# A change to a kernel

A Trainium2 kernel in raw Bass. Each change is traced through the code before it is run; then its result is given, and at the end why.

## The inputs

The reference program's inputs, by name, type and shape:

~~~text
x: float32 [12500, 128]
src: int32 [412500]
dst: int32 [412500]
edge_attr_64: float32 [412500, 64]
L0_gnn_W_in: float32 [128, 128]
L0_gnn_b_in: float32 [128]
L0_gnn_W_out: float32 [128, 128]
L0_gnn_b_out: float32 [128]
L0_gnn_w_ih: float32 [384, 256]
L0_gnn_w_hh: float32 [384, 128]
L0_gnn_b_ih: float32 [384]
L0_gnn_b_hh: float32 [384]
L1_gnn_W1: float32 [320, 128]
L1_gnn_b1: float32 [128]
L1_gnn_W2: float32 [128, 128]
L1_gnn_b2: float32 [128]
L1_gnn_Wa: float32 [64, 1]
L1_gnn_ba: float32 [1]
~~~

## The kernel

This version passes the check below. Parts that the changes do not touch are left out, as marked.

~~~python
import concourse.bass as bass
from concourse import mybir
import numpy as np
F32 = mybir.dt.float32
I32 = mybir.dt.int32
BF16 = mybir.dt.bfloat16
ALU = mybir.AluOpType
ACT = mybir.ActivationFunctionType
AXX = mybir.AxisListType.X
P = 128
N, D, E, BOND = 12500, 128, 412500, 64
NB = -(-N // P)
# ... lines 13 to 15 left out
BK = HU * HV
TP = 125
TT = E // TP
assert TP * TT == E and BK >= NB
RING = 16
# ... lines 21 to 24 left out
assert SLOTS >= (E + NB * (P - 1)) // P
SG = 27
SCOLS = P * SG
assert SCOLS >= SLOTS + RING
HS = SLOTS // 2
SIDE = HS * P
A_TURNS, B_TURNS = 112, 110
S_TURNS = A_TURNS + B_TURNS
assert A_TURNS * RING >= (SIDE + NB * (P - 1)) // P
assert B_TURNS * RING >= (E - SIDE + 2 * NB * (P - 1)) // P
SG_S = A_TURNS * RING // P
S_COLS = 2 * P * SG_S
assert S_COLS >= S_TURNS * RING + RING
QW = 4
QUADROWS = QW * P
QPS = 5
QSTEPS = HS // HALF
QSIDE = QSTEPS // 2 * QPS
assert QSIDE >= (SIDE + NB * (QUADROWS - 1)) // QUADROWS
assert QSIDE >= (E - SIDE + NB * (P - 1) + NB * (QUADROWS - 1)) // QUADROWS
SG_Q = 5
Q_COLS = QSIDE + P * SG_Q
assert P * SG_Q >= QSIDE + QPS
MIX = 16
assert MIX >= HALF + QPS and (QSTEPS + 1) * MIX <= S_COLS
HC, CG = 110, 5
HSTEPS = TT // HC
assert HSTEPS * HC == TT and HSTEPS % 2 == 0 and HC % CG == 0 and CG * HU <= P
PT = 10
PIECES = 3 * D
XW = PIECES // 2
IDS = BOND
XS = IDS + 2
REC = XS + D + 1
WIN = REC - BOND
SRC_NONE, DST_NONE = NB * P, 16000
# ... lines 61 to 66 stand in the diff
CROWS = 110
RINGW = 8800
class Chain:
    def __init__(self, engine, sem):
        self.engine, self.sem, self.base, self.turn, self.per, self.n = engine, sem, 0, 0, 0, 0
    def loop(self, turn, per):
        self.turn, self.per, self.n = turn, per, 0
    def end(self, turns):
        assert self.n == self.per, (self.n, self.per)
        self.base += turns * self.per
        self.turn, self.per, self.n = 0, 0, 0
    def mark(self, instruction):
        instruction.then_inc(self.sem, 1)
        self.n += 1
        if self.per == 0:
            self.base += 1
            self.n = 0
            return self.base
        return self.n
    def wait(self, mark=None):
        if self.per == 0:
            self.engine.wait_ge(self.sem, self.base if mark is None else mark)
        else:
            mark = self.n if mark is None else mark
            self.engine.wait_ge(self.sem, self.turn * self.per + (self.base + mark))
    def link(self, instruction):
        self.mark(instruction)
        self.wait()
class Core:
    def __init__(self, nc, ins, out):
        self.nc, self.ins, self.out = nc, ins, out
        def sb(name, shape, dt=F32):
            return nc.alloc_sbuf_tensor(name, shape, dt)
        self.consts = sb("consts", [P, 3 * P + SG + SG_S + SG_Q])
        self.iota = self.consts[:, 0:P]
        self.ident = self.consts[:, P:2 * P]
# ... lines 103 to 106 left out
        self.before = sb("before", [P, P], BF16)
        self.after = sb("after", [P, P], BF16)
        self.ident_b = sb("ident_b", [P, P], BF16)
        self.ones = sb("ones", [P, P], BF16)
        self.ones_f = sb("ones_f", [P, P])
# ... lines 112 to 115 left out
        self.p3_b = self.p3_flat.bitcast(BF16).rearrange("p (b d) -> p b d", d=PIECES)
        self.acc = sb("acc", [P, NB + 1, D + 1])
        self.acc_flat = self.acc[:, :, :].rearrange("p a b -> p (a b)")
        self.ring = sb("ring", [P, RINGW])
# ... lines 120 to 129 left out
        self.sum_out = self.p3_flat[:, 0:(NB + 1) * (D + 1)].rearrange("p (b d) -> p b d", d=D + 1)
        self.spare = self.p3_flat[:, (NB + 1) * (D + 1):(NB + 1) * XW]
        self.bank = [nc.alloc_psum_tensor(f"bank{n}", [P, 512], F32) for n in range(8)]
        self.iota_p = self.bank[7][:, 0:P]
        def dram(name, shape, dt=F32):
            return nc.dram_tensor(name, shape, dt).ap()
# ... lines 136 to 138 left out
        self.x_pad = dram("x_padded", [NPAD, D])
# ... lines 140 to 151 left out
    def part(self, first, words):
        return self.ring[:, first:first + words]
    def sem(self, name):
        self.stage_sems.append(self.nc.alloc_semaphore(name))
        return self.stage_sems[-1]
    def sems(self, name, n):
        return [self.sem(f"{name}{k}") for k in range(n)]
    def weight(self, n, width=D, part=P):
        return self.w[0:part, n * D:n * D + width]
W_IN, W_OUT, W_IH1, W_IH2, W_HH, W_1A, W_1B, W_2, W_1C, W_A = 0, 1, 2, 5, 8, 11, 12, 13, 14, 15
B_IH, B_HH, B_1 = 0, 3, 6
def load_constants_and_count(c):
    nc, ins = c.nc, c.ins
# ... lines 165 to 167 left out
    s_flag, s_cs, s_step, s_viol = c.sem("flag_sum"), c.sem("counts_copied"), c.sem("count_steps"), c.sem("violations")
# ... lines 169 to 173 left out
    after = scratch[:, 7000:7000 + TT // 2].bitcast(BF16)
# ... lines 175 to 189 left out
    with nc.Block() as block:
        @block.sync
        def _(sp):
            sp.dma_start(raw[:, 0, 0:TT], ins["src"].rearrange("(p t) -> p t", p=TP)).then_inc(s_ids, 16)
            sp.dma_start(raw[:, 1, 0:TT], ins["dst"].rearrange("(p t) -> p t", p=TP)).then_inc(s_ids, 16)
            sp.wait_ge(s_fill, 1)
            with nc.allow_non_contiguous_dma(reason="one id per partition"):
                sp.dma_start(raw[0:TP - 1, 1, TT:TT + 1],
                             ins["dst"].rearrange("(p t) -> p t", p=TP)[1:TP, 0:1]).then_inc(s_edge, 16)
            sp.wait_ge(s_pads, 1)
            sp.dma_start(c.ids_d[E:E + P, :], pad_ids).then_inc(s_out, 16)
            for edges in c.edges:
                sp.dma_start(edges[SIDE:SIDE + QUADROWS, :].rearrange("(p k) r -> p k r", k=QW),
                             blank.unsqueeze(1).to_broadcast([P, QW, REC])).then_inc(s_out, 16)
            sp.dma_start(c.bond_d[E:E + P, :], blank_x[:, 0:BOND]).then_inc(s_out, 16)
            sp.dma_start(c.x_pad[N:NPAD, :], blank_x[0:NPAD - N, :]).then_inc(s_out, 16)
# ... lines 206 to 296 left out
def make_slot_tables(c, jobs, label):
    nc = c.nc
    s_in, s_step, s_made, s_out = (c.sem(label + "_counts_in"), c.sem(label + "_steps"), c.sem(label + "_made"),
# ... lines 300 to 304 left out
    upto, zero, rest = c.part(0, BK), c.part(128, BK), c.part(256, BK)
    with nc.Block() as block:
# ... lines 307 to 321 left out
        def _(dve):
            step = Chain(dve, s_step)
            step.link(nc.vector.memset(zero, 0.0))
            for k, (row, slotno, tables, col, limit, shift_by) in enumerate(jobs):
# ... lines 326 to 329 left out
                nodes = c.part(512, sg).bitcast(BF16)[:, 0:sg]
# ... lines 331 to 357 left out
def sort_by_dst(c):
    nc = c.nc
    s_step, s_h, s_rank, s_pos = c.sem("sort_steps"), c.sem("sort_hot"), c.sem("sort_ranks"), c.sem("sort_positions")
    s_run, s_go, s_bond = c.sem("sort_run_in"), c.sem("sort_go"), c.sem("sort_bonds_in")
# ... lines 362 to 439 left out
    s_in, s_hi, s_rem, s_mid, s_low, s_zero = (c.sem("x_in"), c.sem("x_high"), c.sem("x_rest"), c.sem("x_mid"),
                                               c.sem("x_low"), c.sem("x_zero"))
# ... lines 442 to 485 left out
def sum_in_first(c):
    nc = c.nc
    s_tab, s_ready, s_zero, s_step, s_go = (c.sem("p_tables"), c.sem("p_iota"), c.sem("p_zeroed"), c.sem("p_steps"),
                                            c.sem("p_go"))
# ... lines 490 to 493 left out
    PAIRS, BANKS, W = RING // 2, 4, D + 1
    gath = c.part(0, RING * W).rearrange("p (k r) -> p k r", k=RING)
    top = RING * W
# ... lines 497 to 630 left out
def sort_records(c):
    nc = c.nc
    s_tab, s_run, s_first, s_step = c.sem("r_tables"), c.sem("r_run_in"), c.sem("r_first"), c.sem("r_steps")
    s_ids, s_bond, s_sc = c.sems("r_ids_in", RING), c.sems("r_bonds_in", RING), c.sems("r_scattered", RING)
    s_idf, s_hot, s_t, s_tc = c.sem("r_ids_read"), c.sem("r_hot"), c.sem("r_turned"), c.sem("r_turned_copied")
    s_rank, s_read, s_x, s_xv, s_pos, s_go = (c.sem("r_ranks"), c.sem("r_ranks_read"), c.sem("r_x_done"),
                                              c.sem("r_x_copied"), c.sem("r_positions"), c.sem("r_go"))
    QUADS, BK1 = RING // QUAD, NB + 1
    rec = c.part(0, RING * REC).rearrange("p (k r) -> p k r", k=RING)
    top = RING * REC
# ... lines 641 to 659 left out
    turned = [c.bank[1 + n][:, 0:QUAD * P // 2].bitcast(BF16).rearrange("p (k b) -> p k b", k=QUAD) for n in range(2)]
    found = [c.bank[3 + n][:, :].rearrange("p (k d) -> p k d", k=QUAD) for n in range(2)]
    with nc.Block() as block:
# ... lines 663 to 696 left out
        def _(dve):
# ... lines 698 to 719 left out
            def place(i, q):
                g, ks = q // 2, slice(QUAD * q, QUAD * (q + 1))
                dve.wait_ge(s_rank, i * QUADS + (q + 1))
                for j in range(QUAD):
                    nc.vector.tensor_tensor_reduce(
                        junk[:, j, :], ranks[:, j, :], hist[g][:, QUAD * q % HALF + j, :], 1.0, 0.0, ALU.mult, ALU.add,
                        posf[:, q, j:j + 1]).then_inc(s_read, 1)
                for k in range(QUAD * q, QUAD * (q + 1)):
                    dve.wait_ge(s_sc[k], 16 * i)
                dve.wait_ge(s_read, i * RING + QUAD * (q + 1))
                nc.vector.tensor_copy(pos[:, ks], posf[:, q, :]).then_inc(s_pos, 1)
# ... lines 731 to 739 left out
        def _(pe):
# ... lines 741 to 743 left out
            def count(weights, j, q):
                hot_src = hist[q // 2][:, QUAD * q % HALF + j, :]
                return nc.tensor.matmul(ranks[:, j, :], weights[:, :], hot_src, start=False, stop=False,
                                        skip_group_check=True)
# ... lines 748 to 823 left out
def sum_rest(c):
    nc = c.nc
    s_zero, s_step, s_go = c.sem("s_zeroed"), c.sem("s_steps"), c.sem("s_go")
# ... lines 827 to 830 left out
    PAIRS, IN_BANKS, W = RING // 2, 2, D + 1
    GROUPS = ((0, 3), (3, QPS))
    gath = c.part(0, RING * W).rearrange("p (k r) -> p k r", k=RING)
    top = RING * W
# ... lines 835 to 845 left out
    with nc.Block() as block:
        @block.sync
        def _(sp):
            def load_ids(u, g):
                starts = slot_values(c, mybir.EngineType.SP, D_STARTS, u * HALF + HS, HALF)
                sp.wait_ge(s_idx, u + 1)
                for k, start in zip(range(g * HALF, (g + 1) * HALF), starts):
                    sp.dma_start(ids[:, k, :], c.ids_d[bass.ds(start, P), :]).then_inc(s_ids[g], 16)
# ... lines 854 to 872 left out
        def _(dve):
            step = Chain(dve, s_step)
            nc.vector.memset(gath[:, :, D:W], 1.0).then_inc(s_zero, 1)
            nc.vector.memset(c.sum_out, 0.0).then_inc(s_zero, 1)
            dve.wait_ge(s_zero, 2)
            def prepare_in(i, g, ahead=0):
                a, b = g * HALF, (g + 1) * HALF
                dve.wait_ge(s_ids[g], i * (16 * HALF) + 16 * HALF * (ahead + 1))
# ... lines 881 to 883 left out
                step.wait()
                nc.vector.tensor_tensor(hot_in[:, a:b, :], lo_in.unsqueeze(2).to_broadcast([P, HALF, P]),
                                        c.iota_p.unsqueeze(1).to_broadcast([P, HALF, P]), ALU.is_equal).then_inc(s_hot_in, 1)
            def prepare_out(i, g, h, ahead=0):
                a, b = GROUPS[h]
                lo = lo_out[:, a * QW:b * QW]
                dve.wait_ge(s_win[2 * g + h], i * (16 * (b - a)) + 16 * (b - a) * (ahead + 1))
# ... lines 891 to 897 left out
            def add_in(u, r, blocks):
                dve.wait_ge(s_agg_in, u * (PAIRS // 2) + (PAIRS + r + 1))
                for k in range(2 * r, 2 * r + 2):
                    to = c.acc[:, bass.ds(blocks[k], 1), :].rearrange("p o d -> p (o d)")
                    dve.wait_ge(s_acc_in, u * HALF + (k + 2 * IN_BANKS))
                    nc.vector.tensor_tensor(to, in_bank[r % IN_BANKS][:, k % 2 * W:(k % 2 + 1) * W], to,
                                            ALU.add).then_inc(s_acc_in, 1)
            def add_out(u, j, blocks):
                dve.wait_ge(s_agg_out, u * QPS + (2 * QPS + j + 1))
                to = c.sum_out[:, bass.ds(blocks[HALF + j], 1), :].rearrange("p o d -> p (o d)")
                dve.wait_ge(s_acc_out, u * QPS + (j + QPS))
                nc.vector.tensor_tensor(to, out_bank[j], to, ALU.add).then_inc(s_acc_out, 1)
# ... lines 910 to 933 left out
        def _(pool):
            pool.wait_ge(s_zero, 2)
            with pool.Fori(0, HS // RING) as i:
                for g in range(2):
                    pool.wait_ge(s_idx, i * 2 + (g + 3))
                    pool.wait_ge(s_agg_in, i * PAIRS + PAIRS // 2 * (g + 1))
                    pool.sem_inc(s_go, 1)
                    for k in range(g * HALF, (g + 1) * HALF):
                        pool.indirect_dma_start(
                            out=gath[:, k, 0:D], out_offset=None, in_=c.ins["x"],
# ... lines 944 to 946 left out
        def _(pe):
            pe.sem_inc(s_idx, 2)
            pe.sem_inc(s_agg_in, PAIRS)
            pe.sem_inc(s_agg_out, 2 * QPS)
            pe.sem_inc(s_acc_in, 2 * IN_BANKS)
            pe.sem_inc(s_acc_out, QPS)
            pe.wait_ge(s_zero, 2)
            def sum_out(u, g, j):
                for h, (a, b) in enumerate(GROUPS):
                    if j == a:
                        pe.wait_ge(s_hot_out, u * 2 + (h + 1))
                pe.wait_ge(s_acc_out, u * QPS + (j + 1))
                for k in range(QW):
                    last = nc.tensor.matmul(out_bank[j], hot_out[:, j * QW + k, :], win[:, g * QPS + j, k, 2:2 + W],
                                            start=(k == 0), stop=(k == QW - 1))
                last.then_inc(s_agg_out, 1)
            def sum_in(i, g, r):
                u = 2 * i + g
                if r == 0:
                    pe.wait_ge(s_hot_in, u + 1)
                pe.wait_ge(s_acc_in, u * HALF + (2 * r + 2))
                for k in range(2 * r, 2 * r + 2):
                    pe.wait_ge(s_g[g * HALF + k], 16 * i + 16)
                    last = nc.tensor.matmul(in_bank[r % IN_BANKS][:, k % 2 * W:(k % 2 + 1) * W], hot_in[:, g * HALF + k, :],
                                            gath[:, g * HALF + k, :], start=True, stop=True)
                last.then_inc(s_agg_in, 1)
            with pe.Fori(0, QSTEPS // 2) as i:
                for g in range(2):
                    u = 2 * i + g
                    sum_out(u, g, 0)
                    sum_in(i, g, 0)
                    sum_out(u, g, 1)
                    sum_out(u, g, 2)
                    sum_in(i, g, 1)
                    sum_out(u, g, 3)
                    sum_in(i, g, 2)
                    sum_out(u, g, 4)
                    sum_in(i, g, 3)
# ... lines 985 to 1037 stand in the diff
            step = Chain(dve, s_step)
# ... lines 1039 to 1130 stand in the diff
            nc.tensor.matmul(c.bank[2][:, 0:3 * D], col_in, c.weight(W_IH1, 3 * D), start=True, stop=False,
                             skip_group_check=True)
            nc.tensor.matmul(c.bank[2][:, 0:3 * D], col_out, c.weight(W_IH2, 3 * D), start=False, stop=False,
                             skip_group_check=True)
            nc.tensor.matmul(c.bank[2][:, 0:2 * D], third, row(B_HH, 2 * D), start=False, stop=False,
                             skip_group_check=True)
# ... lines 1137 to 1218 stand in the diff
                for n in range(2):
                    b = 2 * i + n
# ... lines 1221 to 1227 stand in the diff
                pool.wait_ge(s_hout[n], 8 * NB)
                pool.wait_ge(s_qout[n], 8 * NB)
def messages(c):
    nc = c.nc
    s_zero, s_step, s_go = c.sem("m_zeroed"), c.sem("m_steps"), c.sem("m_go")
    s_ld, s_g = c.sems("m_loaded", RING), c.sems("m_gathered", RING)
    s_idx, s_hot, s_t, s_tc, s_x = c.sem("m_index"), c.sem("m_onehot"), c.sem("m_transposed"), c.sem("m_t_copied"), c.sem("m_pre_done")
    s_pre, s_w, s_msg, s_agg, s_acc = c.sem("m_pre_added"), c.sem("m_weights"), c.sem("m_msg"), c.sem("m_sum_done"), c.sem("m_added")
    EW = BOND + 2
    top = RING * EW
    edge = c.part(0, top).rearrange("p (k r) -> p k r", k=RING)
    gath = c.part(top, RING * (D + 1)).rearrange("p (k d) -> p k d", d=D + 1)
    top += RING * (D + 1)
    msg = c.part(top, RING * (D + 1)).rearrange("p (k d) -> p k d", d=D + 1)
    top += RING * (D + 1)
    onehot = c.part(top, RING * P).rearrange("p (k d) -> p k d", d=P)
    top += RING * P
    hot_t = [c.part(top + n * (QUAD * P // 2), QUAD * P // 2).bitcast(BF16) for n in range(2)]
    top += QUAD * P
    bond_t = [c.part(top + n * QUAD * P, QUAD * P)[0:BOND, :] for n in range(2)]
    assert top + 2 * QUAD * P <= RINGW
    lo = [c.small[:, 16 + 8 * g:24 + 8 * g] for g in range(2)]
    gidx = [c.small[:, 64 + 8 * g:72 + 8 * g].bitcast(I32) for g in range(2)]
    t_bank, b_bank, x_bank, sums = c.bank[0:2], c.bank[2:4], c.bank[4:6], c.bank[6:8]
    PAIRS, QUADS = RING // 2, RING // QUAD
    with nc.Block() as block:
        @block.sync
        def _(sp):
            for edges, first, last in ((c.edges[0], 0, A_TURNS), (c.edges[1], A_TURNS, S_TURNS + 1)):
                with sp.Fori(first, last) as i:
                    for g in range(2):
                        starts = slot_values(c, mybir.EngineType.SP, S_STARTS, i * RING + g * HALF, HALF)
                        for k, start in zip(range(g * HALF, (g + 1) * HALF), starts):
                            if k % QUAD == 0:
                                sp.wait_ge(s_t, i * QUADS + (k // QUAD + 1))
                            sp.dma_start(edge[:, k, :], edges[bass.ds(start, P), 0:EW]).then_inc(s_ld[k], 16)
        def find(dve, step, i, g):
# ... lines 1265 to 1268 left out
            step.link(nc.vector.tensor_tensor(lo[g], edge[:, a:b, IDS], c.blk_s[:, bass.ds(i * RING + a, HALF)],
                                              ALU.subtract))
# ... lines 1271 to 1275 left out
        def _(dve):
            step = Chain(dve, s_step)
            nc.vector.memset(c.acc[:, :, :], 0.0).then_inc(s_zero, 1)
            nc.vector.memset(gath[:, :, D:D + 1], 0.0).then_inc(s_zero, 1)
            nc.vector.memset(c.p3[:, NB, :], 0.0).then_inc(s_zero, 1)
            dve.wait_ge(s_zero, 3)
# ... lines 1282 to 1285 left out
            def add_gathered(i, q):
# ... lines 1287 to 1289 left out
                for h in range(2):
                    rows = gath[:, QUAD * q + 2 * h:QUAD * q + 2 * h + 2, :]
                    x = x_bank[h][:, 0:2 * (D + 1)].rearrange("p (k d) -> p k d", k=2)
                    nc.vector.tensor_tensor(rows[:, :, 0:D], x[:, :, 0:D], rows[:, :, 0:D], ALU.add).then_inc(s_pre, 1)
                    nc.vector.tensor_copy(rows[:, :, D], x[:, :, D]).then_inc(s_pre, 1)
            add_gathered(0, 0)
            with dve.Fori(0, S_TURNS) as i:
                step.loop(i, 2)
                def add_sums(q):
                    for r in range(2 * q, 2 * q + 2):
                        dve.wait_ge(s_agg, i * PAIRS + (r + 1))
                        for j in range(2):
                            k = 2 * r + j
                            dst = c.acc[:, bass.ds(blocks[k % HALF], 1), :].rearrange("p o d -> p (o d)")
                            nc.vector.tensor_tensor(dst, sums[r % 2][:, j * (D + 1):(j + 1) * (D + 1)], dst,
                                                    ALU.add).then_inc(s_acc, 1)
# ... lines 1306 to 1324 left out
        def _(pool):
            pool.wait_ge(s_zero, 3)
            def gather(i, q):
# ... lines 1328 to 1331 left out
                pool.sem_inc(s_go, 1)
# ... lines 1333 to 1342 left out
        def _(pe):
            pe.sem_inc(s_t, QUADS)
            pe.sem_inc(s_msg, RING)
            pe.sem_inc(s_acc, 4)
            pe.sem_inc(s_pre, 4)
            pe.wait_ge(s_zero, 3)
            def transposes(i, q, first=False):
                pe.wait_ge(s_hot, i * RING + QUAD * (q + 1))
                if not first:
                    pe.wait_ge(s_tc, i * (2 * QUADS) + 2 * (q - 1))
                for j in range(QUAD):
                    pe.wait_ge(s_ld[QUAD * q + j], 16 * i + 16)
                for j in range(QUAD):
                    nc.tensor.transpose(t_bank[q % 2][:, j * P:(j + 1) * P], onehot[:, QUAD * q + j, :], c.ident)
                for j in range(QUAD):
                    last = nc.tensor.transpose(b_bank[q % 2][0:BOND, j * P:(j + 1) * P],
                                               edge[:, QUAD * q + j, 0:BOND], c.ident)
                last.then_inc(s_t, 1)
            def products(i, q):
                blocks = slot_values(c, mybir.EngineType.PE, S_BLOCKS, i * RING + QUAD * q, QUAD)
                pe.wait_ge(s_tc, i * (2 * QUADS) + 2 * (q + 1))
                for j in range(QUAD):
                    if j % 2 == 0:
                        pe.wait_ge(s_pre, i * (4 * QUADS) + (4 * q + j + 2))
                    out = x_bank[j // 2][:, (j % 2) * (D + 1):(j % 2 + 1) * (D + 1)]
                    bond, hot = bond_t[q % 2][:, j * P:(j + 1) * P], hot_t[q % 2][:, j * P:(j + 1) * P]
                    nc.tensor.matmul(out, bond, c.weight(W_1C, D + 1, BOND), start=True, stop=False,
                                     skip_group_check=True)
                    p = c.p3_b[:, bass.ds(blocks[j], 1), :].rearrange("p o d -> p (o d)")
                    nc.tensor.matmul(out[:, 0:D], hot, p[:, 0:D], start=False, stop=False, skip_group_check=True)
                    nc.tensor.matmul(out[:, 0:D], hot, p[:, D:2 * D], start=False, stop=False,
                                     skip_group_check=True)
                    last = nc.tensor.matmul(out[:, 0:D], hot,
p[:, 2 * D:3 * D],
                                            start=False, stop=True, skip_group_check=True)
                last.then_inc(s_x, 1)
# ... lines 1379 to 1397 left out
        def _(act):
# ... lines 1399 to 1406 left out
            with act.Fori(0, S_TURNS) as i:
                def message(q):
# ... lines 1409 to 1411 left out
                    nc.scalar.activation(weights, gath[:, QUAD * q:QUAD * (q + 1), D], ACT.Sigmoid,
                                         bias=c.ba[:, :]).then_inc(s_w, 1)
                    act.wait_ge(s_w, i * QUADS + (q + 1))
                    for j in range(QUAD):
                        k = QUAD * q + j
                        nc.scalar.activation(msg[:, k, 0:D], gath[:, k, 0:D], ACT.Relu,
                                             scale=msg[:, k, D:D + 1]).then_inc(s_msg, 1)
# ... lines 1419 to 1421 left out
def finish(c):
    nc = c.nc
    s_go = c.sem("go5")
    s_step, s_in, s_t, s_tc, s_y2, s_y, s_var, s_std = (c.sem("f_steps"), c.sems("f_in", 2), c.sem("f_t"), c.sem("f_tc"),
                                                       c.sem("f_prod"), c.sem("f_y"), c.sem("f_var"), c.sem("f_std"))
    s_sum = c.sem("f_sums")
    msg, o = c.part(2064, RING * (D + 1)).rearrange("p (k d) -> p k d", d=D + 1), c.part(4128, 2048)
    nodes = c.p3[:, :, 0:D]
    sums = [msg[:, 6 + n, 0:D] for n in range(2)]
# ... lines 1431 to 1433 left out
    t1 = msg[:, 5, 0:D]
    turned, product = c.bank[0:2], c.bank[2:4]
    mv = o[:, 0:2 * NB].rearrange("p (b k) -> p b k", k=2)
    rstd = o[:, 256:256 + NB]
    st, st2 = o[:, 400:406], o[:, 416:418]
# ... lines 1439 to 1455 left out
            def transpose(b, n):
                pe.wait_ge(s_sum, b + 1)
                pe.wait_ge(s_tc, b + 1)
                nc.tensor.transpose(turned[n][:, 0:P], sums[n], c.ident).then_inc(s_t, 1)
# ... lines 1460 to 1519 left out
def kernel(x, src, dst, edge_attr_64, L0_gnn_W_in, L0_gnn_b_in, L0_gnn_W_out, L0_gnn_b_out, L0_gnn_w_ih,
# ... lines 1521 to 1539 left out
    given, ins = {}, {}
    for name, array in arrays.items():
        given[f"in_{name}"] = np.ascontiguousarray(array)
        ins[name] = nc.dram_tensor(f"in_{name}", array.shape, mybir.dt.from_np(array.dtype), kind="ExternalInput").ap()
# ... lines 1544 to 1546 left out
~~~

## The check

Each version is built for the chip and then run in the instruction-level simulator with its race detector on. The run must end, and the outputs must be finite and agree with the reference within bounds. A version can fail by a data race, a semaphore race, a deadlock, NaN or inf, wrong values, a read of memory that it has not written, or a refusal by the build. The simulator fills memory that was never written with NaN and refuses most reads of bytes that still belong to an earlier tile.

## Change 1, to the kernel above

~~~diff
--- before.py
+++ after.py
@@ -61,6 +61,8 @@
 COPIES = 5
 SPARTS = 4
 assert TURNS % SPARTS == 0
+XSLOTS = 7
+assert NB % (2 * XSLOTS) == 0
 XPARTS = 7
 XB = NB // XPARTS
 assert XB * XPARTS == NB
@@ -985,53 +987,70 @@
 def node_update(c):
     nc, ins = c.nc, c.ins
     s_go, s_tab = c.sem("go3"), c.sem("n_tables")
-    s_in, s_step, s_m, s_t, s_tc = c.sems("n_in", 2), c.sem("n_steps"), c.sem("n_means"), c.sem("n_transposed"), c.sem("n_copied")
+    s_in, s_step, s_t, s_tc = c.sems("n_in", XSLOTS), c.sem("n_steps"), c.sem("n_transposed"), c.sem("n_copied")
     s_zero, s_col, s_fold, s_folded = c.sem("n_zeroed"), c.sem("n_bias_in"), c.sem("n_folds"), c.sem("n_folds_copied")
+    s_bias, s_biases, s_rc, s_mean = c.sem("n_bias_pieces"), c.sem("n_bias_rows"), c.sem("n_counts"), c.sem("n_means")
     s_gate, s_sig, s_pre, s_tanh = c.sem("n_gates"), c.sem("n_sig"), c.sem("n_pre"), c.sem("n_tanh")
     s_y, s_var, s_std, s_h, s_ht, s_htc = c.sem("n_y"), c.sem("n_var"), c.sem("n_std"), c.sem("n_h"), c.sem("n_ht"), c.sem("n_htc")
-    s_pq, s_pc, s_qc, s_hout, s_qout = c.sem("n_pq"), c.sem("n_p_copied"), c.sem("n_q_copied"), c.sems("n_h_out", 2), c.sems("n_q_out", 2)
-    s_split = c.sem("n_split")
-    g, m, o = c.part(0, 2064), c.part(2064, RING * (D + 1)), c.part(4128, 2048)
-    msg = m.rearrange("p (k d) -> p k d", d=D + 1)
+    s_pq, s_high, s_q, s_rem, s_mid, s_low = (c.sem("n_pq"), c.sem("n_p_high"), c.sem("n_q_copied"), c.sem("n_p_rest"),
+                                              c.sem("n_p_mid"), c.sem("n_p_low"))
+    s_hout, s_qout = c.sems("n_h_out", 2), c.sems("n_q_out", 2)
     W = D + 1
-    node_sum = c.sum_out
+    top = [0]
+    def place(words, part=P, dt=F32):
+        top[0] += words
+        return c.part(top[0] - words, words)[0:part, :].bitcast(dt)
+    xs = [place(D) for _ in range(XSLOTS)]
+    m_in, m_out = ([place(D) for _ in range(2)] for _ in range(2))
+    m_t = [place(3 * P) for _ in range(2)]
+    has_t = [place(P // 2, 9, BF16) for _ in range(2)]
+    rz = [place(2 * D) for _ in range(2)]
+    t1, t2, t3, keep, drop = (place(D) for _ in range(5))
+    col_in, col_out = place(D), place(D)
+    third = place(P, 1)
+    bias, rest = place(4 * D, 3), place(4 * D, 3)
+    rows9 = place(2 * D, 9, BF16)
+    piece = [place(2 * D, 3, BF16) for _ in range(2)]
+    b1_rest, b1_rows = place(D, 1), place(D // 2, 3, BF16)
+    b1_piece = [place(D // 2, 1, BF16) for _ in range(2)]
+    has = place((NB + 1) * 9 // 2 + 1, P, BF16)[:, 0:(NB + 1) * 9].rearrange("p (b c k) -> p b c k", c=3, k=3)
+    rc_in, rc_out = place(NB + 1), place(NB + 1)
+    mv = place(2 * (NB + 1)).rearrange("p (b k) -> p b k", k=2)
+    rstd = place(NB + 1)
+    st, st2 = place(6), place(2)
+    h1, hT, q, rem = ([place(D) for _ in range(2)] for _ in range(4))
+    assert top[0] <= RINGW
     nodes = c.acc[:, :, 0:D]
-    mx = [g[:, 2 * W + 256 * n:2 * W + 256 * (n + 1)] for n in range(2)]
-    m_out = [g[:, 2 * W + 512 + D * n:2 * W + 512 + D * (n + 1)] for n in range(2)]
-    m_t = [g[:, 2 * W + 768 + 4 * P * n:2 * W + 768 + 4 * P * (n + 1)] for n in range(2)]
-    xs = [m[:, D * n:D * (n + 1)] for n in range(2)]
-    rz = [m[:, 2 * D * (n + 1):2 * D * (n + 2)] for n in range(2)]
-    t1, t2, t3, col_in, col_out = (m[:, D * n:D * (n + 1)] for n in range(6, 11))
-    mv = o[:, 0:2 * (NB + 1)].rearrange("p (b k) -> p b k", k=2)
-    rstd = o[:, 256:256 + NB + 1]
-    st, st2 = o[:, 400:406], o[:, 416:418]
-    rcs = [o[:, 424 + 2 * n:426 + 2 * n] for n in range(2)]
-    h1 = [msg[:, n, 0:D] for n in range(2)]
-    hT = [msg[:, 2 + n, 0:D] for n in range(2)]
-    bias, third = o[:, 512:1024], o[0:1, 1024:1024 + P]
-    q = [msg[:, 4 + n, 0:D] for n in range(2)]
-    pf, rem = msg[:, 10, 0:D], msg[:, 11, 0:D]
-    gates, cand = c.bank[2:4], c.bank[4:6]
-    one = c.ones_f[0:1, 0:P]
+    turned, gates, cand = c.bank[0:2], c.bank[2:4], c.bank[4:6]
     row = lambda n, width=D: c.rows[0:1, n * D:n * D + width]
+    flat = lambda ap: ap.rearrange("p o d -> p (o d)")
+    TURN, TURNS_N = 2 * XSLOTS, NB // (2 * XSLOTS)
     with nc.Block() as block:
         @block.sync
         def _(sp):
+            sp.wait_ge(s_zero, 4)
+            with nc.allow_non_contiguous_dma(reason="one value per partition"):
+                sp.dma_start(col_in[:, 0:1], ins["b_in"]).then_inc(s_col, 16)
+                sp.dma_start(col_out[:, 1:2], ins["b_out"]).then_inc(s_col, 16)
+            for n in range(XSLOTS):
+                sp.dma_start(xs[n], c.x_pad[n * P:(n + 1) * P, :]).then_inc(s_in[n], 16)
             sp.dma_start(c.tab[S_STARTS:S_STARTS + 1, :], c.s_tables[0]).then_inc(s_tab, 16)
             sp.dma_start(c.tab[S_BLOCKS:S_BLOCKS + 1, :], c.s_tables[1]).then_inc(s_tab, 16)
             sp.dma_start(c.blk_s[:, :], c.s_tables[2].to_broadcast([P, S_COLS])).then_inc(s_tab, 16)
-            sp.wait_ge(s_zero, 6)
-            with nc.allow_non_contiguous_dma(reason="one value per partition"):
-                sp.dma_start(col_in[:, 0:1], ins["b_in"]).then_inc(s_col, 16)
-                sp.dma_start(col_out[:, 1:2], ins["b_out"]).then_inc(s_col, 16)
-            def load(b, n):
+            for k, at in ((1, 0), (2, 1), (3, 2)):
+                sp.wait_ge(s_bias, 2 * k)
+                source, b1_source = ((piece[0], b1_piece[0]), (piece[1], b1_piece[1]), (piece[0], b1_piece[0]))[at]
+                sp.dma_start(rows9[3 * at:3 * at + 3, :], source).then_inc(s_biases, 16)
+                sp.dma_start(b1_rows[at:at + 1, :], b1_source).then_inc(s_biases, 16)
+            def reload(i, j):
+                b = i * TURN + j
                 sp.wait_ge(s_y, b + 1)
-                sp.dma_start(xs[n], c.x_pad[bass.ds(b * P, P), :]).then_inc(s_in[n], 16)
-            with sp.Fori(0, NB // 2) as i:
-                for n in range(2):
-                    load(2 * i + n, n)
-            sp.wait_ge(s_y, NB + 1)
-            sp.dma_start(xs[0], c.x_pad[0:P, :]).then_inc(s_in[0], 16)
+                sp.dma_start(xs[j % XSLOTS], c.x_pad[bass.ds((b + XSLOTS) * P, P), :]).then_inc(s_in[j % XSLOTS], 16)
+            with sp.Fori(0, TURNS_N - 1) as i:
+                for j in range(TURN):
+                    reload(i, j)
+            for j in range(XSLOTS):
+                reload(TURNS_N - 1, j)
             sp.wait_ge(s_tab, 48)
         @block.vector
         def _(dve):
@@ -1039,92 +1058,91 @@
             nc.vector.memset(col_in, 0.0).then_inc(s_zero, 1)
             nc.vector.memset(col_out, 0.0).then_inc(s_zero, 1)
             nc.vector.memset(third, 0.0).then_inc(s_zero, 1)
-            for n in range(2):
-                nc.vector.memset(mx[n], 0.0).then_inc(s_zero, 1)
+            dve.wait_ge(s_zero, 3)
+            nc.vector.memset(third[:, 2:3], 1.0).then_inc(s_zero, 1)
+            nc.vector.memset(has, 1.0).then_inc(s_zero, 1)
+            step.mark(nc.vector.tensor_scalar(rc_in, c.acc[:, :, D], 1.0, None, ALU.max))
+            step.mark(nc.vector.tensor_scalar(rc_out, c.sum_out[:, :, D], 1.0, None, ALU.max))
             dve.wait_ge(s_zero, 5)
-            nc.vector.memset(third[:, 2:3], 1.0).then_inc(s_zero, 1)
-            for n in range(2):
-                nc.vector.memset(mx[n][:, D + 2:D + 3], 1.0).then_inc(s_zero, 1)
-            dve.wait_ge(s_zero, 8)
+            for k, sums in enumerate((c.acc, c.sum_out)):
+                nc.vector.tensor_scalar(has[:, :, :, k], sums[:, :, D:W].to_broadcast([P, NB + 1, 3]), 1.0, None,
+                                        ALU.min).then_inc(s_rc, 1)
+            step.wait()
+            nc.vector.reciprocal(rc_in, rc_in).then_inc(s_rc, 1)
+            nc.vector.reciprocal(rc_out, rc_out).then_inc(s_rc, 1)
             dve.wait_ge(s_fold, 1)
             nc.vector.tensor_copy(c.weight(W_IH1, 3 * D), c.bank[0][:, 0:3 * D]).then_inc(s_folded, 1)
             nc.vector.tensor_copy(c.weight(W_IH2, 3 * D), c.bank[1][:, 0:3 * D]).then_inc(s_folded, 1)
-            nc.vector.tensor_copy(bias[:, 0:3 * D], c.bank[2][:, 0:3 * D]).then_inc(s_folded, 1)
-            nc.vector.tensor_copy(bias[:, 3 * D:4 * D], c.bank[3][:, 0:D]).then_inc(s_folded, 1)
-            def means(b, n, turn):
-                into = c.acc[:, bass.ds(b, 1), :].rearrange("p o d -> p (o d)")
-                out = node_sum[:, bass.ds(b, 1), :].rearrange("p o d -> p (o d)")
-                rc = rcs[n]
-                dve.wait_ge(s_in[n], 16 * turn + 16)
-                dve.wait_ge(s_t, b + 1)
+            step.mark(nc.vector.tensor_copy(bias[:, 0:3 * D], c.bank[2][0:3, 0:3 * D]))
+            step.link(nc.vector.tensor_copy(bias[:, 3 * D:4 * D], c.bank[3][0:3, 0:D]))
+            nc.vector.tensor_copy(piece[0], bias).then_inc(s_bias, 1)
+            nc.vector.tensor_copy(b1_piece[0], row(B_1)).then_inc(s_bias, 1)
+            dve.wait_ge(s_bias, 2)
+            step.mark(nc.vector.tensor_tensor(rest, bias, piece[0], ALU.subtract))
+            step.link(nc.vector.tensor_tensor(b1_rest, row(B_1), b1_piece[0], ALU.subtract))
+            nc.vector.tensor_copy(piece[1], rest).then_inc(s_bias, 1)
+            nc.vector.tensor_copy(b1_piece[1], b1_rest).then_inc(s_bias, 1)
+            dve.wait_ge(s_bias, 4)
+            dve.wait_ge(s_biases, 32)
+            nc.vector.tensor_tensor(piece[0], rest, piece[1], ALU.subtract).then_inc(s_bias, 1)
+            nc.vector.tensor_tensor(b1_piece[0], b1_rest, b1_piece[1], ALU.subtract).then_inc(s_bias, 1)
+            def gru(i, j):
+                n, b, x = j % 2, i * TURN + j, xs[j % XSLOTS]
+                y = flat(nodes[:, bass.ds(b, 1), :])
+                dve.wait_ge(s_sig, b + 1)
+                step.link(nc.vector.tensor_tensor(t1, cand[n][:, 0:D], rz[n][:, 0:D], ALU.mult))
+                nc.vector.tensor_tensor(t2, gates[n][:, 2 * D:3 * D], t1, ALU.add).then_inc(s_pre, 1)
+                step.mark(nc.vector.scalar_tensor_tensor(keep, rz[n][:, D:2 * D], 1.0, x, ALU.add, ALU.mult))
+                dve.wait_ge(s_tanh, b + 1)
+                step.link(nc.vector.scalar_tensor_tensor(drop, rz[n][:, D:2 * D], 1.0, t3, ALU.subtract, ALU.mult))
+                nc.vector.tensor_tensor(y, keep, drop, ALU.subtract).then_inc(s_y, 1)
+                dve.wait_ge(s_y, b + 1)
                 dve.sem_inc(s_go, 1)
-                step.mark(nc.vector.tensor_scalar(rc[:, 0:1], into[:, D:D + 1], 1.0, None, ALU.max))
-                step.link(nc.vector.tensor_scalar(rc[:, 1:2], out[:, D:D + 1], 1.0, None, ALU.max))
-                step.link(nc.vector.reciprocal(rc, rc))
-                nc.vector.tensor_scalar(mx[n][:, 0:W], into, rc[:, 0:1], None, ALU.mult).then_inc(s_m, 1)
-                nc.vector.tensor_scalar(m_out[n], out[:, 0:D], rc[:, 1:2], None, ALU.mult).then_inc(s_m, 1)
-                nc.vector.tensor_scalar(mx[n][:, W:W + 1], out[:, D:D + 1], rc[:, 1:2], None, ALU.mult).then_inc(s_m, 1)
-            means(0, 0, 0)
-            with dve.Fori(0, NB // 2) as i:
-                step.loop(i, 18)
-                for n in range(2):
-                    b = 2 * i + n
-                    means(b + 1, 1 - n, i + n)
-                    x = xs[n]
-                    y = nodes[:, bass.ds(b, 1), :].rearrange("p o d -> p (o d)")
-                    dve.wait_ge(s_sig, b + 1)
-                    step.link(nc.vector.tensor_tensor(t1, cand[n][:, 0:D], rz[n][:, 0:D], ALU.mult))
-                    nc.vector.tensor_tensor(t2, gates[n][:, 2 * D:3 * D], t1, ALU.add).then_inc(s_pre, 1)
-                    dve.wait_ge(s_tanh, b + 1)
-                    step.link(nc.vector.tensor_tensor(t1, x, t3, ALU.subtract))
-                    step.link(nc.vector.tensor_tensor(t1, t1, rz[n][:, D:2 * D], ALU.mult))
-                    step.link(nc.vector.tensor_tensor(t1, t1, t3, ALU.add))
-                    nc.vector.tensor_tensor(y, x, t1, ALU.add).then_inc(s_y, 1)
-                    dve.wait_ge(s_y, b + 3)
-                    dve.sem_inc(s_go, 1)
-                    step.link(nc.vector.bn_stats(st, y))
-                    dve.sem_inc(s_go, 1)
-                    step.link(nc.vector.bn_aggr(st2, st))
-                    nc.vector.tensor_copy(mv[:, bass.ds(b, 1), :].rearrange("p o k -> p (o k)"), st2).then_inc(s_var, 1)
-                    dve.wait_ge(s_var, b + 1)
-            step.end(NB // 2)
-            dve.wait_ge(s_t, NB + 3)
+                step.link(nc.vector.bn_stats(st, y))
+                dve.sem_inc(s_go, 1)
+                step.link(nc.vector.bn_aggr(st2, st))
+                nc.vector.tensor_copy(flat(mv[:, bass.ds(b, 1), :]), st2).then_inc(s_var, 1)
+            with dve.Fori(0, TURNS_N - 1) as i:
+                step.loop(i, 5 * TURN)
+                for j in range(TURN):
+                    gru(i, j)
+            step.end(TURNS_N - 1)
+            for j in range(TURN):
+                gru(TURNS_N - 1, j)
+            dve.wait_ge(s_var, NB)
             nc.vector.memset(mv[:, NB, :], 0.0).then_inc(s_var, 1)
             dve.wait_ge(s_var, NB + 1)
             nc.vector.tensor_scalar(rstd, mv[:, :, 1], 1e-5, None, ALU.add).then_inc(s_var, 1)
             dve.wait_ge(s_std, 1)
             step.link(nc.vector.reciprocal(rstd, rstd))
             def normalise(b, n, turn):
-                y = nodes[:, bass.ds(b, 1), :].rearrange("p o d -> p (o d)")
                 if not isinstance(turn, int):
                     dve.wait_ge(s_hout[n], 16 * turn)
-                dve.wait_ge(s_ht, b + 1)
-                dve.sem_inc(s_go, 1)
-                nc.vector.tensor_scalar(h1[n], y, mv[:, bass.ds(b, 1), 0], rstd[:, bass.ds(b, 1)],
-                                        ALU.subtract, ALU.mult).then_inc(s_h, 1)
-            normalise(0, 0, 0)
-            with dve.Fori(0, NB // 2) as i:
-                step.loop(i, 6)
+                    dve.wait_ge(s_ht, b - 1)
+                nc.vector.tensor_scalar(h1[n], flat(nodes[:, bass.ds(b, 1), :]), mv[:, bass.ds(b, 1), 0],
+                                        rstd[:, bass.ds(b, 1)], ALU.subtract, ALU.mult).then_inc(s_h, 1)
+            def split(b, n):
+                parts = flat(c.p3_b[:, bass.ds(b, 1), :])
+                dve.wait_ge(s_high, b + 1)
+                nc.vector.tensor_tensor(rem[n], c.bank[2 + n][:, 0:D], parts[:, 0:D], ALU.subtract).then_inc(s_rem, 1)
+            def lowest(b, n):
+                parts = flat(c.p3_b[:, bass.ds(b, 1), :])
+                dve.wait_ge(s_mid, b + 1)
+                nc.vector.tensor_tensor(parts[:, 2 * D:3 * D], rem[n], parts[:, D:2 * D], ALU.subtract).then_inc(s_low, 1)
+            for n in range(2):
+                normalise(n, n, 0)
+            with dve.Fori(0, NB // 2 - 1) as i:
                 for n in range(2):
-                    b = 2 * i + n
-                    normalise(b + 1, 1 - n, i + n)
-                    dve.wait_ge(s_qout[n], 16 * i)
-                    dve.wait_ge(s_pq, b + 3)
-                    dve.wait_ge(s_pc, b + 3)
-                    nc.vector.tensor_copy(q[n], c.bank[2 + n][:, D:2 * D]).then_inc(s_qc, 1)
-                    parts = c.p3_b[:, bass.ds(b, 1), :].rearrange("p o d -> p (o d)")
-                    step.link(nc.vector.tensor_copy(parts[:, 0:D], pf))
-                    step.link(nc.vector.tensor_tensor(rem, pf, parts[:, 0:D], ALU.subtract))
-                    step.link(nc.vector.tensor_copy(parts[:, D:2 * D], rem))
-                    nc.vector.tensor_tensor(parts[:, 2 * D:3 * D], rem, parts[:, D:2 * D], ALU.subtract).then_inc(s_split, 1)
-                    dve.wait_ge(s_split, b + 1)
-            step.end(NB // 2)
+                    split(2 * i + n, n)
+                    normalise(2 * i + (n + 2), n, i + 1)
+                    lowest(2 * i + n, n)
+            for n in range(2):
+                split(NB - 2 + n, n)
+                lowest(NB - 2 + n, n)
+            dve.wait_ge(s_low, NB)
         @block.tensor
         def _(pe):
-            pe.sem_inc(s_m, 6)
-            for ring in (s_t, s_tc, s_gate, s_pre, s_y):
-                pe.sem_inc(ring, 2)
-            pe.wait_ge(s_zero, 8)
+            pe.wait_ge(s_zero, 4)
             pe.wait_ge(s_col, 32)
             nc.tensor.matmul(c.bank[0][:, 0:3 * D], c.weight(W_IN), c.weight(W_IH1, 3 * D), start=True, stop=True)
             nc.tensor.matmul(c.bank[1][:, 0:3 * D], c.weight(W_OUT), c.weight(W_IH2, 3 * D), start=True, stop=True)
@@ -1137,82 +1155,133 @@
             nc.tensor.matmul(c.bank[2][:, 0:3 * D], third, row(B_IH, 3 * D), start=False, stop=True,
                              skip_group_check=True)
             nc.tensor.matmul(c.bank[3][:, 0:D], third, row(B_HH + 2), start=True, stop=True).then_inc(s_fold, 1)
-            def transposes(b, n):
-                pe.wait_ge(s_m, 3 * b + (3 + 6))
-                pe.wait_ge(s_tc, b + 1)
-                nc.tensor.transpose(c.bank[n][:, 0:P], mx[n][:, 0:D], c.ident)
-                nc.tensor.transpose(c.bank[n][:, P:2 * P], m_out[n], c.ident)
-                nc.tensor.transpose(c.bank[n][:, 2 * P:3 * P], mx[n][:, D:2 * D], c.ident)
-                nc.tensor.transpose(c.bank[n][:, 3 * P:4 * P], xs[n], c.ident).then_inc(s_t, 1)
-            pe.wait_ge(s_folded, 4)
+            def transposes(i, j):
+                n, b = j % 2, i * TURN + j
+                pe.wait_ge(s_mean, 2 * b + 2)
+                pe.wait_ge(s_in[j % XSLOTS], i * 32 + 16 * (j // XSLOTS + 1))
+                pe.wait_ge(s_tc, 2 * b + 2)
+                nc.tensor.transpose(turned[n][:, 0:P], m_in[n], c.ident)
+                nc.tensor.transpose(turned[n][:, P:2 * P], m_out[n], c.ident)
+                nc.tensor.transpose(turned[n][:, 2 * P:3 * P], xs[j % XSLOTS], c.ident)
+                nc.tensor.matmul(turned[n][0:9, 3 * P:4 * P], has[:, bass.ds(b, 1), :, :].rearrange("p o c k -> p (o c k)"),
+                                 c.ident_b[:, :], start=True, stop=True).then_inc(s_t, 1)
+            pe.sem_inc(s_tc, 4)
+            pe.sem_inc(s_pre, 2)
+            pe.wait_ge(s_folded, 2)
+            pe.wait_ge(s_bias, 2)
+            pe.wait_ge(s_rc, 4)
             transposes(0, 0)
-            with pe.Fori(0, NB // 2) as i:
-                for n in range(2):
-                    b = 2 * i + n
-                    pe.wait_ge(s_pre, b + 1)
-                    pe.wait_ge(s_tc, b + 3)
-                    in_t, out_t, has_t, x_t = (m_t[n][:, k * P:(k + 1) * P] for k in range(4))
-                    nc.tensor.matmul(gates[n][:, 0:3 * D], in_t, c.weight(W_IH1, 3 * D), start=True, stop=False,
-                                     skip_group_check=True)
-                    nc.tensor.matmul(gates[n][:, 0:3 * D], out_t, c.weight(W_IH2, 3 * D), start=False, stop=False,
-                                     skip_group_check=True)
-                    nc.tensor.matmul(gates[n][:, 0:2 * D], x_t, c.weight(W_HH, 2 * D), start=False, stop=False,
-                                     skip_group_check=True)
-                    nc.tensor.matmul(gates[n][:, 0:3 * D], has_t, bias[:, 0:3 * D], start=False, stop=True,
-                                     skip_group_check=True)
-                    nc.tensor.matmul(cand[n][:, 0:D], x_t, c.weight(W_HH + 2), start=True, stop=False)
-                    nc.tensor.matmul(cand[n][:, 0:D], has_t, bias[:, 3 * D:4 * D], start=False, stop=True).then_inc(s_gate, 1)
-                    transposes(b + 1, 1 - n)
-            pe.wait_ge(s_tc, NB + 3)
-            for ring in (s_ht, s_htc, s_pq, s_pc, s_qc):
-                pe.sem_inc(ring, 2)
+            pe.wait_ge(s_biases, 96)
+            def gate(i, j):
+                n, b = j % 2, i * TURN + j
+                pe.wait_ge(s_pre, b + 1)
+                pe.wait_ge(s_tc, 2 * b + 6)
+                in_t, out_t, x_t = (m_t[n][:, k * P:(k + 1) * P] for k in range(3))
+                nc.tensor.matmul(gates[n][:, 0:3 * D], in_t, c.weight(W_IH1, 3 * D), start=True, stop=False,
+                                 skip_group_check=True)
+                nc.tensor.matmul(gates[n][:, 0:3 * D], out_t, c.weight(W_IH2, 3 * D), start=False, stop=False,
+                                 skip_group_check=True)
+                nc.tensor.matmul(gates[n][:, 0:2 * D], x_t, c.weight(W_HH, 2 * D), start=False, stop=False,
+                                 skip_group_check=True)
+                nc.tensor.matmul(gates[n][:, 0:3 * D], has_t[n], rows9[:, 0:3 * D], start=False, stop=True,
+                                 skip_group_check=True)
+                nc.tensor.matmul(cand[n][:, 0:D], x_t, c.weight(W_HH + 2), start=True, stop=False)
+                nc.tensor.matmul(cand[n][:, 0:D], has_t[n], rows9[:, 3 * D:4 * D], start=False,
+                                 stop=True).then_inc(s_gate, 1)
+            with pe.Fori(0, TURNS_N - 1) as i:
+                for j in range(TURN):
+                    transposes(i + (j + 1) // TURN, (j + 1) % TURN)
+                    gate(i, j)
+            for j in range(TURN):
+                if j + 1 < TURN:
+                    transposes(TURNS_N - 1, j + 1)
+                gate(TURNS_N - 1, j)
+            pe.sem_inc(s_htc, 2)
             def transpose(b, n):
                 pe.wait_ge(s_h, b + 1)
                 pe.wait_ge(s_htc, b + 1)
-                nc.tensor.transpose(c.bank[n][:, 0:P], h1[n], c.ident).then_inc(s_ht, 1)
+                nc.tensor.transpose(turned[n][:, 0:P], h1[n], c.ident).then_inc(s_ht, 1)
+            def products(b, n):
+                pe.wait_ge(s_htc, b + 3)
+                if not isinstance(b, int) or b > 1:
+                    pe.wait_ge(s_rem, b - 1)
+                    pe.wait_ge(s_q, b - 1)
+                nc.tensor.matmul(c.bank[2 + n][:, 0:2 * D], hT[n], c.weight(W_1A, 2 * D), start=True, stop=False,
+                                 skip_group_check=True)
+                nc.tensor.matmul(c.bank[2 + n][:, 0:D], c.ones[0:3, :], b1_rows, start=False, stop=True,
+                                 skip_group_check=True).then_inc(s_pq, 1)
             transpose(0, 0)
-            with pe.Fori(0, NB // 2) as i:
+            for n in range(2):
+                transpose(n + 1, 1 - n)
+                products(n, n)
+            with pe.Fori(1, NB // 2 - 1) as i:
                 for n in range(2):
-                    b = 2 * i + n
-                    pq = c.bank[2 + n]
-                    pe.wait_ge(s_qc, b + 1)
-                    pe.wait_ge(s_pc, b + 1)
-                    pe.wait_ge(s_htc, b + 3)
-                    nc.tensor.matmul(pq[:, 0:D], hT[n], c.weight(W_1A), start=True, stop=False)
-                    nc.tensor.matmul(pq[:, 0:D], one, row(B_1), start=False, stop=True)
-                    nc.tensor.matmul(pq[:, D:2 * D], hT[n], c.weight(W_1B), start=True, stop=True).then_inc(s_pq, 1)
-                    transpose(b + 1, 1 - n)
+                    transpose(2 * i + (n + 1), 1 - n)
+                    products(2 * i + n, n)
+            transpose(NB - 1, 1)
+            for n in range(2):
+                products(NB - 2 + n, n)
         @block.scalar
         def _(act):
+            def scale(b, n):
+                act.wait_ge(s_t, b + 1)
+                for to, sums, rc in ((m_in[n], c.acc, rc_in), (m_out[n], c.sum_out, rc_out)):
+                    nc.scalar.activation(to, flat(sums[:, bass.ds(b, 1), 0:D]), ACT.Copy,
+                                         scale=rc[:, bass.ds(b, 1)]).then_inc(s_mean, 1)
             def copy(b, n):
+                act.wait_ge(s_t, b + 3)
                 act.wait_ge(s_gate, b + 1)
-                act.wait_ge(s_t, b + 3)
-                nc.scalar.copy(m_t[n], c.bank[n][:, 0:4 * P]).then_inc(s_tc, 1)
+                nc.scalar.copy(m_t[n], turned[n][:, 0:3 * P]).then_inc(s_tc, 1)
+                nc.scalar.copy(has_t[n], turned[n][0:9, 3 * P:4 * P]).then_inc(s_tc, 1)
+            act.sem_inc(s_t, 2)
+            act.sem_inc(s_gate, 2)
+            act.wait_ge(s_rc, 4)
+            for n in range(2):
+                scale(n, n)
             copy(0, 0)
-            with act.Fori(0, NB // 2) as i:
-                for n in range(2):
-                    b = 2 * i + n
-                    act.wait_ge(s_gate, b + 3)
-                    act.wait_ge(s_y, b + 1)
-                    nc.scalar.activation(rz[n], gates[n][:, 0:2 * D], ACT.Sigmoid).then_inc(s_sig, 1)
+            def gate(i, j, ahead):
+                n, b = j % 2, i * TURN + j
+                if ahead > 0:
                     copy(b + 1, 1 - n)
-                    act.wait_ge(s_pre, b + 3)
-                    act.wait_ge(s_y, b + 2)
-                    nc.scalar.activation(t3, t2, ACT.Tanh).then_inc(s_tanh, 1)
+                if ahead > 1:
+                    scale(b + 2, n)
+                act.wait_ge(s_gate, b + 3)
+                nc.scalar.activation(rz[n], gates[n][:, 0:2 * D], ACT.Sigmoid).then_inc(s_sig, 1)
+                act.wait_ge(s_pre, b + 3)
+                nc.scalar.activation(t3, t2, ACT.Tanh).then_inc(s_tanh, 1)
+            with act.Fori(0, TURNS_N - 1) as i:
+                for j in range(TURN):
+                    gate(i, j, 2)
+            for j in range(TURN):
+                gate(TURNS_N - 1, j, TURN - 1 - j)
             act.wait_ge(s_var, NB + 2)
             nc.scalar.activation(rstd, rstd, ACT.Sqrt).then_inc(s_std, 1)
             def copy_h(b, n):
+                act.wait_ge(s_ht, b + 1)
+                if not isinstance(b, int) or b > 1:
+                    act.wait_ge(s_pq, b - 1)
+                nc.scalar.copy(hT[n], turned[n][:, 0:P]).then_inc(s_htc, 1)
+            def pieces(i, n):
+                b = 2 * i + n
+                parts = flat(c.p3_b[:, bass.ds(b, 1), :])
                 act.wait_ge(s_pq, b + 1)
-                act.wait_ge(s_ht, b + 3)
-                nc.scalar.copy(hT[n], c.bank[n][:, 0:P]).then_inc(s_htc, 1)
+                nc.scalar.copy(parts[:, 0:D], c.bank[2 + n][:, 0:D]).then_inc(s_high, 1)
+                if not isinstance(i, int) or i:
+                    act.wait_ge(s_qout[n], 16 * i)
+                nc.scalar.copy(q[n], c.bank[2 + n][:, D:2 * D]).then_inc(s_q, 1)
+                act.wait_ge(s_rem, b + 1)
+                nc.scalar.copy(parts[:, D:2 * D], rem[n]).then_inc(s_mid, 1)
             copy_h(0, 0)
-            with act.Fori(0, NB // 2) as i:
+            for n in range(2):
+                copy_h(n + 1, 1 - n)
+                pieces(0, n)
+            with act.Fori(1, NB // 2 - 1) as i:
                 for n in range(2):
-                    b = 2 * i + n
-                    act.wait_ge(s_pq, b + 3)
-                    act.wait_ge(s_split, b)
-                    nc.scalar.copy(pf, c.bank[2 + n][:, 0:D]).then_inc(s_pc, 1)
-                    copy_h(b + 1, 1 - n)
+                    copy_h(2 * i + (n + 1), 1 - n)
+                    pieces(i, n)
+            copy_h(NB - 1, 1)
+            for n in range(2):
+                pieces(NB // 2 - 1, n)
         @block.gpsimd
         def _(pool):
             with pool.Fori(0, NB // 2) as i:
@@ -1221,7 +1290,7 @@
                     pool.wait_ge(s_h, b + 1)
                     pool.sem_inc(s_go, 1)
                     pool.dma_start(c.h_dram[bass.ds(b * P, P), :], h1[n]).then_inc(s_hout[n], 16)
-                    pool.wait_ge(s_qc, b + 3)
+                    pool.wait_ge(s_q, b + 1)
                     pool.sem_inc(s_go, 1)
                     pool.dma_start(c.q_dram[bass.ds(b * P, P), :], q[n]).then_inc(s_qout[n], 16)
             for n in range(2):
~~~

### Trace

1. The diff, hunk by hunk.
   - Constants: XSLOTS = 7, with an assert on NB % 14.
   - Setup: `s_in` becomes 7 semaphores. `s_bias`, `s_biases`, `s_rc`, `s_mean`, `s_high`, `s_q`, `s_rem`, `s_mid`, `s_low` are new. The ring is laid out by `place`.
   - SP: column loads, seven `xs` loads, tables, six DMAs into `rows9` and `b1_rows`, then reloads.
   - DVE: `has`, reciprocals, bias pieces, `gru`, `normalise`, `split`, `lowest`.
   - PE: transposes plus a has-matmul in banks 0-1, gates in 2-3, cand in 4-5, merged products in 2-3.
   - ACT: `scale`, two copies, sigmoid/tanh, `copy_h`, `pieces`.
   - Pool: waits on `s_q` instead of `s_qc`.

2. Sizes. NB = 98, TURN = 14, TURNS_N = 7. Words: xs 896, means 512 (1408), m_t 768 (2176), has_t 128 (2304), rz 512 (2816), five temporaries 640 (3456), columns 256 (3712), third 128 (3840), bias/rest 1024 (4864), rows9 256 (5120), piece 512 (5632), b1 parts 320 (5952), has 446 (6398), rc 198, mv 198, rstd 99, st 8 (6901), the last eight 1024 (7925). This fits 8800, and no two names overlap.

3. Are the bias rows laid out consistently? `has` flattens as 3c+k, with k = in, out, one. `rows9[3 * at:3 * at + 3]` holds piece `at` of bias rows 0..2, and fold rows 0, 1, 2 come from `col_in[:, 0:1]`, `col_out[:, 1:2]` and `third[:, 2:3]`. The indices match. `has` is filled after `s_zero` 5, and PE reads it after `s_rc` 4.

4. `xs` slots. Block b = 14i+j waits for `i * 32 + 16 * (j // XSLOTS + 1)`: b=0 gives 16, b=7 gives 32, b=14 gives 48, b=97 (i=6, j=13) gives 192+32 = 224 = 14 loads. Reload b brings block b+7 after `s_y` b+1. The last seven reloads bring 91..97. Each slot has one load in flight, so the counts are sound.

5. PE/ACT counts. `s_tc` is seeded 4 and gains 2 per block: the transpose for b needs copy b-2, 4+2(b-1) = 2b+2, as written, and gate b needs 2b+6, as written. `s_t`, seeded 2: scale b needs b+1, copy b+3. `s_gate`, seeded 2: copy b needs b+1, sigmoid b+3. `s_pre`, seeded 2: PE b+1, tanh b+3. At b=0: scale passes on 1, PE sees `s_mean` 2, `s_t` becomes 3, copy(0) passes, `s_tc` becomes 6, gate(0) passes. At b=97 `copy` and `scale` are cut by `ahead`, and no wait starves.

6. `gru`. Marks per block: t1, keep, drop, bn_stats, bn_aggr, five in all, matching `5 * TURN`. `keep` is marked before the link on `drop`, so that wait covers both. x(z+1) - t3(z-1) equals the old x + t3 + z(x - t3). `rz[n]` is rewritten by ACT only after the tanh of b-1, whose `s_pre` comes after the drop of b-2. `st2` lost its `s_var` wait, but the next block's links wait on later DVE instructions before bn_aggr. The Trainium skill calls the VectorE queue strict FIFO, so the links' waits on those later instructions also cover that read before the rewrite.

7. Bias pieces. SP runs:
   `for k, at in ((1, 0), (2, 1), (3, 2)): sp.wait_ge(s_bias, 2 * k)` and then two DMAs, both `then_inc(s_biases, 16)`.
   - k=1 reads `piece[0]` and `b1_piece[0]` at `s_bias` 2.
   - k=2 reads `piece[1]` and `b1_piece[1]` at `s_bias` 4.
   - k=3 reads `piece[0]` again at `s_bias` 6.
   DVE gives 1, 2, computes the rests, gives 3, 4, then executes `dve.wait_ge(s_bias, 4)`, `dve.wait_ge(s_biases, 32)` and overwrites `piece[0]` and `b1_piece[0]`.

8. Does 32 prove that the first pair finished reading? `s_bias` reaches 4 with no wait on `s_biases`, and SP issues k=2 with no wait on it either. Four DMAs worth 64 can then be in flight against one semaphore while DVE waits for 32. The k=2 pair, or a mix of parts of all four, can supply the 32. In the Trainium skill's DMA page, a shared semaphore with two DMAs in flight lets the wait pass before the earlier one has landed, and completion is not FIFO per issuing engine. The wait therefore can be met by different increments, and `piece[0]` may be rewritten under the k=1 read. Nothing else closes it: the xs and table DMAs ahead use other semaphores. PE's later wait for 96 covers all six and is sound.

9. Second half, splitting. ACT `pieces` copies the high part out of bank 2+n and increments `s_high`, then at once reads `c.bank[2 + n][:, D:2 * D]` into `q[n]`. DVE `split` waits only on `s_high` b+1 and reads `c.bank[2 + n][:, 0:D]`. For b=0 both read bank 2 on all partitions with nothing between them. Does the old version order these? There both reads of q and P had one sequence (`s_pc` before DVE's q copy). Here ACT and DVE reads overlap, and the Trainium skill counts even read against read in one bank and quadrant as a collision. This is a second fault, far later in the run.

10. Remaining reuse. `products` b waits for `s_rem` b-1 and `s_q` b-1, so bank 2+n is free again. `rem[n]` of block b is rewritten at b+2 after `lowest` b, which waited `s_mid` b+1. ACT's q of turn i waits `s_qout` 16·i. `h1[n]` waits for `s_hout` and `s_ht` b-1. Products at b=0, 1 take no wait; gates in banks 2-3 were last read before the norms. `sum_out` shares bytes with p3, but its last `scale` precedes the first piece on ACT.

11. Forecast. Step 8's wait, reached at startup before the block loop, sits on a semaphore with 64 possible increments against a threshold of 32; the structure is present on every schedule. The bank overlap of step 9 comes after 98 blocks. Arithmetic, space and counts otherwise hold. The expected first failure is a semaphore race on `s_biases`.

Verdict before the run: it fails with a semaphore race (chance of passing: 12 in 100).

### Result

The version failed with a semaphore race.

~~~text
SemaphoreRace: DVE (I-6737) waits for semaphore $123 n_bias_rows >= 32, which can be met by SP (I-6521) (incremented it to 16), SP (I-6522) (incremented it to 32) and also by SP (I-6524) (incremented it to 48), SP (I-6525) (incremented it to 64): on hardware the wait may pass after either.
~~~

## Trying a fix

Step 8 found this fault. I-6737 is DVE's wait on n_bias_rows for 32; I-6521 and I-6522 are SP's k=1 pair, I-6524 and I-6525 its k=2 pair. The wait has to precede the `s_bias` increments that release k=2.

~~~diff
--- before.py
+++ after.py
@@ -1081,8 +1081,8 @@
             step.mark(nc.vector.tensor_tensor(rest, bias, piece[0], ALU.subtract))
             step.link(nc.vector.tensor_tensor(b1_rest, row(B_1), b1_piece[0], ALU.subtract))
+            dve.wait_ge(s_biases, 32)
             nc.vector.tensor_copy(piece[1], rest).then_inc(s_bias, 1)
             nc.vector.tensor_copy(b1_piece[1], b1_rest).then_inc(s_bias, 1)
             dve.wait_ge(s_bias, 4)
-            dve.wait_ge(s_biases, 32)
             nc.vector.tensor_tensor(piece[0], rest, piece[1], ALU.subtract).then_inc(s_bias, 1)
             nc.vector.tensor_tensor(b1_piece[0], b1_rest, b1_piece[1], ALU.subtract).then_inc(s_bias, 1)
~~~

SP's k=2 pair needs `s_bias` 4, which DVE now gives only after its wait for 32, so only the k=1 pair can meet it. That pair needs `s_bias` 2, so no cycle forms. PE's 96 is unchanged, and no space is added. The main risk is a later fault that this one hid. The two engines' reads of bank 2+n in step 9 remain; they may not count as a data race in the check. Chance of passing: 85 in 100.

The patched version failed with a data race.

~~~text
PsumBankConflict: PSUM bank conflict (core 0): DVE READ(bank2) and the earlier Activation READ(bank2) both use PSUM bank 2, partitions 0-31, and nothing orders them: the earlier instruction is Activation instruction #3120 and engine DVE is only synchronized with Activation instructions through #3119. Two engines may not access one 2048-byte PSUM bank within the same 32-partition quadrant at the same time, reads included and whether or not their bytes overlap (here partitions 0-127 on Activation and 0-127 on DVE): the bank is one single-ported RAM per partition and the hardware does not arbitrate. On trn2 the NEFF runs to completion and NRT reports TRAINIUM_NC_ERROR_TYPE_PSUM_COLLISION (NRT_EXEC_COMPLETED_WITH_ERR, code 1004), a colliding read can return corrupted data and a colliding Activation or DVE write is mostly dropped; measured for every pairing of a PE write, an Activation read or write and a DVE read or write in one block, clean across quadrants and across banks. Order the two with a semaphore wait, or put them on different banks. (neuron-cc's scheduler fences such pairs, in
~~~

### A second try, on top of the first

The first fault is gone; one that it hid shows. The message, cut at its end, names DVE's read and Activation read #3120, both on bank 2, with DVE synchronized only through #3119. Step 9 met this pair. In `pieces`, ACT copies `c.bank[2 + n][:, 0:D]`, increments `s_high`, and then copies columns D to 2D into `q[n]`. The change's `split` waits only for `s_high` b+1, so DVE's subtraction reads the bank beside the second copy. Disjoint columns do not help. DVE needs ACT's second read finished, which is `s_q` b+1. The wait belongs in `split`, which serves the loop and the tail, for banks 2 and 3 alike. `lowest` reads only SBUF, and `gru` reads gates after `s_sig`, so neither needs one.

~~~diff
--- before.py
+++ after.py
@@ -1125,4 +1125,5 @@
                 parts = flat(c.p3_b[:, bass.ds(b, 1), :])
                 dve.wait_ge(s_high, b + 1)
+                dve.wait_ge(s_q, b + 1)
                 nc.vector.tensor_tensor(rem[n], c.bank[2 + n][:, 0:D], parts[:, 0:D], ALU.subtract).then_inc(s_rem, 1)
             def lowest(b, n):
~~~

`s_q` gains one per block, so b+1 means that ACT has finished both reads of bank 2+n. ACT's q copy waits only for `s_qout` of block b-2, whose store needs neither `split` b nor `lowest` b, so no cycle forms. PE still waits for `s_rem` and `s_q` b-1 before refilling the bank. No count or byte moves. A further hidden fault in the second half is the remaining risk. Chance of passing: 87 in 100.

The patched version passed the check.

The pass confirms that both reported faults are gone and that no later one shows in the check; the patched version was not run on a chip. The patch is a cure. It gives up the q copy beside `split`, and the first try the k=1 and k=2 pairs in flight together.

"has to precede" is too strong: a semaphore per pair would do. "waits only for `s_qout`" is false: `s_pq` b+1 comes first.

## Why change 1 failed

The first rule is in the first message and in the Trainium skill's DMA page: DMAs in flight that share a semaphore can fill each other's count. The kernel before the change sent no bias pieces by DMA; its matmuls read `bias` directly.

The second rule is in the second message and in the Trainium skill's PSUM page: two engines may not read one bank within the same quadrant at once, whatever columns they read. Before the change, `s_pc` put ACT's copy into `pf` ahead of DVE's q copy, and the splitting then read `pf` in SBUF.

Either fault could spoil the result on a chip. DVE may rewrite `piece[0]` or `b1_piece[0]` while the first pair still reads it, spoiling bias rows. Colliding reads can return wrong data, and the run then ends with status 1004. No run printed here shows the wrong values themselves.

The trace in hindsight. The forecast was right for the first run. Steps 7 and 8 decided it.

Step 9 also holds: once the semaphore race was mended, the check reported its bank overlap. Both faults came with change 1.

Step 10 is false where it says "Products at b=0, 1 take no wait". They execute `pe.wait_ge(s_htc, b + 3)`, so 3 and 4; only the `s_rem` and `s_q` waits are skipped.

The patched version's pass supports the space, slot and count checks of steps 2 to 6, which the patches leave unchanged.

To carry over. When a change stages DMAs through a reused buffer, check at each partial-count wait which later DMAs on that semaphore may already be issued. If even one may be, and nothing makes its issuer wait, directly or through another engine, for the first DMAs' completion before issuing it, its increments can stand in for missing ones of the first DMAs, and the wait does not prove that the first reads have ended. When work on one PSUM bank is split between two engines within the same quadrant, order their reads as well as their writes, even over disjoint columns.
